# A change to a kernel

A Trainium2 kernel in raw Bass. Each change is traced through the code before it is run; then its result is given, and at the end why.

## The inputs

From the reference program:

~~~python
kernel_name = 'mk_flamingo_gated_d1_seqx_r4_45ef9e'
~~~

The reference program's inputs, by name, type and shape:

~~~text
x: float32 [4, 512, 512]
ctx_1024: float32 [4, 512, 256]
g_xattn: float32 [1]
g_ffn: float32 [1]
L0_xattn_in_proj_w: float32 [512, 256]
L0_xattn_conv_w: float32 [512, 1, 4]
L0_xattn_conv_b: float32 [512]
L0_xattn_x_proj_w: float32 [48, 512]
L0_xattn_dt_proj_w: float32 [512, 16]
L0_xattn_dt_proj_b: float32 [512]
L0_xattn_A_log: float32 [512, 16]
L0_xattn_D: float32 [512]
L0_ffn_w1: float32 [2048, 512]
L0_ffn_w2: float32 [2048, 512]
L0_ffn_w3: float32 [512, 2048]
~~~

## The kernel

This version passes the check below. Parts that the changes do not touch are left out, as marked.

~~~python
from contextlib import ExitStack
import concourse.bass as bass
from concourse import mybir
from concourse.alu_op_type import AluOpType as ALU
ACT = mybir.ActivationFunctionType
AX = mybir.AxisListType
F32 = mybir.dt.float32
BF16 = mybir.dt.bfloat16
F8 = mybir.dt.float8e4
F16 = mybir.dt.float16
P = 128
NB, L, DM = 4, 512, 512
DC = 256
NS, RANK = 16, 16
NE = DM // P
KC = DC // P
FF = 2048
KF = FF // P
NCH = FF // 512
TAPS = 4
WCOLS = DM * FF // P
GN = 2
STEPS = NS // GN
PER = NE * STEPS
ALL = NB * PER
NH = 6
LEAD = 4
MAGIC = 12582912.0
# ... lines 29 to 34 stand in the diff
NW = 3 * WCOLS // WC
SPLIT = (2, 3)
HALF = L // 2
END = 13
SLOTS = ALL - LEAD + 1
TILE = (38, 44, 50, 56, 70, 76, 82, 88, 94, 100, 106, 112, 118, 124, 130, 136)
def tile_slot(i):
    return TILE[i]
# ... lines 43 to 47 left out
class Line:
# ... lines 49 to 51 left out
    def did(self, ins, mark=None):
        ins.then_inc(self.sem, self.step)
        self.n += self.step
        if mark is not None:
            self.at[mark] = self.n
    def now(self):
        return self.sem, self.n
    def of(self, mark):
        return self.sem, self.at[mark] if self.known else self.at.get(mark, self.step)
def build(nc, book, x, ctx_t, in_w, xp_w, dt_w, weights, consts, out):
    u_dram = nc.dram_tensor("u_scratch", [NB, P, NE, L], F32).ap()
    xd_dram = nc.dram_tensor("xd_scratch", [NB, ROWS, L], F32).ap()
    with ExitStack() as ctx:
        def sb(name, shape, dt=F32):
            return ctx.enter_context(nc.sbuf_tensor(name, shape, dt))
# ... lines 67 to 70 left out
        def loads(name):
            return Line(sem("d_" + name), book, name, 16)
        wqa = sb("wq", [P, 12288])
        bb, cc = sb("bb", [P, NS, L]), sb("cc", [P, NS, L])
        hh = [sb(f"hh{i}", [P, GN, L]) for i in range(NH)]
        pair_a = sb("pair", [P, 6, L])
        xin, gbuf = sb("xin", [P, NE, L]), sb("gbuf", [P, NE, L])
        stage_a = sb("stage", [P, WC])
        room = sb("room", [P, 6912])
        cst = sb("cst", [P, 96])
        ident, ones = sb("ident", [P, P]), sb("ones", [P, P])
        diag_d = sb("diag_d", [P, NE, P])
# ... lines 83 to 88 stand in the diff
        def view(of, at, *shape):
            n = 1
            for m in shape:
                n *= m
            v = of[:, at:at + n]
            if len(shape) == 2:
                v = v.rearrange("p (a b) -> p a b", a=shape[0])
            if len(shape) == 3:
                v = v.rearrange("p (a b c) -> p a b c", a=shape[0], b=shape[1])
            return v
        wq = wqa[:, 0:3 * WCOLS // 4].bitcast(F8).rearrange("p (a b) -> p a b", a=3)
        u_s = view(wqa, 4096, NE, L)
        xd, xdt = view(wqa, 8192, 512), view(wqa, 8704, 512)
        xpad0 = [view(wqa, 4096 + 516 * e, 516) for e in range(NE)]
        acc0 = [view(stage_a, 512 * e, 512) for e in range(NE)]
        dt2, u2, du2 = [[pair_a[:, 2 * i, :], pair_a[:, 2 * i + 1, :],
                         view(wqa, 9216 + 1024 * i, L), view(wqa, 9728 + 1024 * i, L)] for i in range(3)]
        spare = view(hh[NH - 2].rearrange("p a b -> p (a b)"), 0, 512)
        pick = view(hh[NH - 1].rearrange("p a b -> p (a b)"), 0, NB, P)
        ctx_sb = [view(room, 0, KC, L), view(wqa, 7168, KC, L)]
        ipw = view(room, 1024, KC, DM)
        diag_w = view(room, 2048, NE, TAPS, P)
        xpad = [view(room, 4096 + 516 * i, 516) for i in range(2)]
        vbuf = [view(room, 5128 + 512 * i, 512) for i in range(2)]
        x2 = [view(room, 0, NE, L), view(stage_a, 0, NE, L)]
# ... lines 114 to 121 stand in the diff
                 view(room, 2048, WC), view(room, 4096, WC), view(wqa, 3 * WCOLS // 4, WC)]
        cw = cst[:, 0:16].rearrange("p (e k) -> p e k", e=NE)
        cb, dskip = cst[:, 16:20], cst[:, 24:28]
# ... lines 125 to 134 left out
        wsum, wtot, wmean, winv = small(NW), small(3), small(3), small(3)
# ... lines 136 to 145 left out
        d_const, d_in, d_x = loads("consts"), loads("in"), loads("x")
        d_w = [loads("in_w_first"), loads("in_w_rest")]
        d_ctx0 = [loads("ctx_first"), loads("ctx_second")]
        d_ctx = [loads("ctx_even"), loads("ctx_odd")]
        d_u = [loads("u_even"), loads("u_odd")]
        d_stage = [loads(f"stage{i}") for i in range(6)]
        d_bw, d_dt = loads("bw"), loads("dt_rows")
# ... lines 153 to 158 stand in the diff
        FV, FA, FP = line("front_vector"), line("front_scalar"), line("front_tensor")
        GV, GA, GP = line("softplus_vector"), line("softplus_scalar"), line("dt_proj_tensor")
        HA = line("state_scalar")
        CV = line("vector_products")
        BV, BP = line("first_products"), line("first_rows_of_b")
        ZV, ZA, ZG, ZP = line("z_vector"), line("z_scalar"), line("z_pool"), line("z_tensor")
        WV, WA, WP = line("weight_vector"), line("weight_scalar"), line("weight_tensor")
        YV, YA = line("y_vector"), line("y_scalar")
        MV, MA, MP, MG = line("mlp_vector"), line("mlp_scalar"), line("mlp_tensor"), line("mlp_pool")
        hl = sb("hl", [P, NE, NS])
        heads = sb("heads", [P, GN])
        zero4 = sb("zero4", [P, 4])
# ... lines 171 to 185 left out
        def in_proj(pe, b, e, bank):
            for k in range(KC):
                if b == 0 and e == 0:
                    pe.wait_ge(*d_ctx0[k].of("all"))
                mm = pe.matmul(bank[:, :], ipw[:, k, e * P:(e + 1) * P], ctx_sb[b % 2][:, k, :],
                               start=(k == 0), stop=(k == KC - 1))
            FP.did(mm, ("in", b, e))
        def x_proj(pe, b, e):
            pe.wait_ge(*(FV if b else FA).of(("u", b, e)))
            if b > 1 and e == 0:
                pe.wait_ge(*FA.of(("xd", b - 1)))
                if b == NB - 1:
                    pe.wait_ge(*WV.of("mean"))
            elif b and e == 0:
                pe.wait_ge(*GV.of(("du", NE - 1)))
            mm = pe.matmul(bank_t[0:ROWS, :], xpw[:, e, :], u_at(b, e), start=(e == 0), stop=(e == NE - 1))
# ... lines 202 to 205 left out
        def dt_proj(pe, g):
# ... lines 207 to 214 left out
            elif g % 2 == 0:
# ... lines 216 to 221 left out
                if n > 3:
                    pe.wait_ge(*MV.of(("g", tile_before(n), NCH - 1)))
            else:
# ... lines 225 to 228 left out
                else:
                    pe.wait_ge(*MV.of(("h", tile_before(n), NCH - 1)))
            if b in SPLIT:
                h, p = g // 2 % 2, g % 2
                for j in range(2):
                    q = 2 * p + j
                    mm = pe.matmul(dt_bank(g)[:, HALF * j:HALF * (j + 1)], dtw[:, q * P:(q + 1) * P],
                                   rows[:, HALF * h:HALF * (h + 1)], start=True, stop=True)
            else:
                q = g % NE
                mm = pe.matmul(dt_bank(g)[:, :], dtw[:, q * P:(q + 1) * P], rows[:, :],
# ... lines 240 to 247 left out
        def conv_tensor(pe, b, e):
            pe.wait_ge(*FA.of(("ev", b, e)))
            if b == 1 and e == 0:
                pe.wait_ge(*PV.of("diag_w"))
                pe.wait_ge(*GV.of(("du", 1)))
            for k in range(TAPS):
                mm = pe.matmul(conv_bank(e)[:, :], diag_w[:, e, k, :], xpad[e % 2][:, k:k + L],
# ... lines 255 to 278 left out
        def spread_tensor(pe, n):
            if n == 0:
                pe.wait_ge(*PV.of("pick"))
# ... lines 282 to 294 left out
        def first_front_scalar(act):
            for e in range(NE):
                act.wait_ge(*FP.of(("in", 0, e)))
                if e == 0:
                    act.wait_ge(*PV.of("half"))
# ... lines 300 to 369 left out
        def variance_scalar(act):
            act.wait_ge(*ZV.of("rows"))
            act.wait_ge(*PV.of("consts"))
            ZA.did(act.activation(rstd_h, xmv[:, :, 1], ACT.Identity, bias=eps), "var")
        def z_scales(act, b):
# ... lines 375 to 381 left out
            act.wait_ge(*ZA.now())
# ... lines 383 to 386 left out
        def z_turn_slot(i):
            b, q = i // NE, i % NE
            return z_slot(i) + (1 if b == 0 else 2)
        def z_turned_by(i):
            return i - NE if i < NE * (NB - 1) else i - NE + 1
        def z_turned_in(i):
            return i + NE if i < 2 * NE else i + NE - 1 if 2 * NE < i < 3 * NE + 1 else None
# ... lines 394 to 402 left out
        def z_scalar(act, i):
# ... lines 404 to 408 left out
            else:
# ... lines 410 to 414 left out
                else:
                    act.wait_ge(*MV.of(("g", z_turned_by(i) - 1, NCH - 1)))
            act.wait_ge(*ZA.of(("scales", b)))
# ... lines 418 to 422 left out
        def z_vector(v, i):
            v.wait_ge(*ZA.of(("z", i)))
            ZV.did(v.scalar_tensor_tensor(out=z_at(i), in0=(bank_a if i >= NE else bank_b)[:, :], scalar=1.0,
                                          in1=z_at(i), op0=ALU.add, op1=ALU.mult), ("zz", i))
        def z_turn_tensor(pe, i):
# ... lines 428 to 431 left out
            elif b == 0:
                pe.wait_ge(*YV.of(("p", i - 1)))
            else:
                pe.wait_ge(*MA.of(("xqT", z_turned_by(i))))
            for c in range(NE):
                mm = pe.transpose(bank_t[:, c * P:(c + 1) * P], z_at(i)[:, c * P:(c + 1) * P], ident[:, :])
            ZP.did(mm, ("zt", i))
        def z_turn_scalar(act, i):
            act.wait_ge(*ZP.of(("zt", i)))
            if i == NE:
                act.wait_ge(*WV.of("gx"))
            ZA.did(act.activation(gbuf[:, i % NE, :], bank_t[:, :], ACT.Identity, scale=gx_h), ("gT", i))
        def columns(of, q):
# ... lines 445 to 450 left out
        def y_first(v, g):
# ... lines 452 to 455 left out
            v.wait_ge(*YV.now())
            YV.did(v.tensor_tensor(columns(x2[0], g), by_rows(bank_t[:, :]), columns(xin, g), ALU.add), ("p", g))
        def gate(v, g):
            b, q = g // NE, g % NE
            v.wait_ge(s_sum, STEPS * (g + 1))
            v.wait_ge(*ZA.of(("gT", g)))
            YV.did(v.tensor_tensor(bank_y[:, :], bank_y[:, :], gbuf[:, q, :], ALU.mult))
            if b in SPLIT:
# ... lines 464 to 467 left out
                v.wait_ge(*YV.now())
# ... lines 469 to 473 left out
            if g == NE:
                v.wait_ge(*WA.of(("sign", NW - 1)))
            v.wait_ge(*YV.now())
            YV.did(v.tensor_tensor(columns(x2[b % 2], q), by_rows(bank_y[:, :]), columns(xin, q), ALU.add), ("y", g))
        def x_done(i):
            b = i // NE
            if b == 0:
                return YV.of(("p", NE - 1))
            return YV.of(("y", NE * b + (1 if b in SPLIT and i % NE < 2 else NE - 1)))
# ... lines 483 to 494 left out
        def weight_sum(act, i):
            s = stage[sum_stage(i)]
            act.wait_ge(*d_stage[sum_stage(i)].of(("sum", i)))
            WA.did(act.activation(s, s, ACT.Abs, accum_out=wsum[:, i:i + 1]), ("sum", i))
        def weight_sum_vector(v, i):
            v.wait_ge(*d_stage[sum_stage(i)].of(("sum", i)))
            WV.did(v.tensor_reduce(wsum[:, i:i + 1], stage[sum_stage(i)], AX.X, ALU.add, apply_absolute_value=True),
                   ("sum", i))
        def weight_total(pe):
            pe.wait_ge(*WA.of(("sum", NW - 2)))
# ... lines 505 to 510 stand in the diff
            v.wait_ge(*WV.now())
            for m in range(3):
# ... lines 513 to 518 stand in the diff
            WV.did(v.tensor_scalar(m1, wmean[:, 0:1], 1e-5 / 127.0, None, ALU.mult))
            WV.did(v.tensor_scalar(m2, wmean[:, 1:2], 1e-5 / 127.0, None, ALU.mult))
            WV.did(v.tensor_scalar(m12h, wmean[:, 0:1], wmean[:, 1:2], 0.5e-10 / (127.0 * 127.0), ALU.mult, ALU.mult))
            WV.did(v.tensor_scalar(g3d, wmean[:, 2:3], gates[:, 1:2], 1.0 / 127.0, ALU.mult, ALU.mult))
            v.wait_ge(*WV.now())
        def weight_round(v, i, k):
# ... lines 525 to 527 left out
            WV.did(v.scalar_tensor_tensor(out=s, in0=s, scalar=winv[:, i // 4:i // 4 + 1],
# ... lines 529 to 532 left out
        def weight_round_scalar(act, i):
            s = stage[round_stage(i)]
            act.wait_ge(*d_stage[round_stage(i)].of(("round", i)))
            act.wait_ge(*WV.of("gx"))
            WA.did(act.activation(s, s, ACT.Identity, bias=magic, scale=winv[:, i // 4:i // 4 + 1]), ("round", i))
        def weight_sign(act, i):
            act.wait_ge(*(WA if rounded_by_scalar(i) else WV).of(("round", i)))
            if i == 4:
                act.wait_ge(*WA.of(("sign", 3)))
# ... lines 542 to 572 left out
        def exp(act, k, parts=(0, 1)):
            b, q, s = where(k)
            g = k // STEPS
            if 0 in parts:
                if k < 2:
                    act.wait_ge(*PV.of("zeros"))
# ... lines 579 to 582 left out
                else:
                    act.wait_ge(s_scan, k - 1)
                if k == 0:
                    act.wait_ge(*PV.of("a_neg"))
# ... lines 587 to 606 left out
        def keep_state(act, k):
            if split(k) and where_split(k)[1] == 0:
# ... lines 609 to 611 left out
                else:
                    act.wait_ge(s_scan, k + 1)
                state = flat(dbank[k % 2] if c_by_vector(k) else hh[k % NH])
                HA.did(act.activation(hl[:, q, n:n + 4], quarters(state)[:, :, HALF - 1], ACT.Copy), k)
        def scan(v, k):
# ... lines 617 to 631 left out
            ins.then_inc(s_scan, 1)
# ... lines 633 to 638 left out
        def times_c_vector(v, k):
            b, q, s = where(k)
            v.wait_ge(s_scan, k + 1)
# ... lines 642 to 654 left out
        def times_c(g_, k):
            b, q, s = where(k)
            g_.wait_ge(s_scan, k + 1)
# ... lines 658 to 673 left out
        def sums(pe, k):
            b, q, s = where(k)
            g = k // STEPS
            if s == 0:
                if g > NE:
                    pe.wait_ge(*YV.of(("y", g - 1)))
                elif g:
                    pe.wait_ge(*YA.of(("y", g - 1)))
                else:
                    pe.wait_ge(*PV.of("diag_d"))
# ... lines 684 to 688 left out
                for c in range(NE):
                    d = 2 * (q % 2) + c // 2 if split(k) else q
                    mm = pe.matmul(bank_y[:, c * P:(c + 1) * P], u2[g % 4][:, c * P:(c + 1) * P], diag_d[:, d, :],
                                   start=(c == 0), stop=False, skip_group_check=True)
                mm.then_inc(s_seed, 1)
# ... lines 694 to 699 left out
            for j in range(2 * NE // parts):
                for c in range(parts):
                    at = (j * parts + c) * P
                    mm = pe.matmul(bank_y[:, (first + c) * P:(first + c + 1) * P], flat(hh[k % NH])[:, at:at + P],
                                   ident[:, :], start=False, stop=(s == STEPS - 1 and at == 7 * P),
                                   is_transpose=True, skip_group_check=True)
            mm.then_inc(s_sum, 1)
        w1q = wq[:, 0, :].rearrange("p (k n) -> p k n", k=NE)
        w2q = wq[:, 1, :].rearrange("p (k n) -> p k n", k=NE)
        w3q = wq[:, 2, :].rearrange("p (k n) -> p k n", k=KF)
# ... lines 710 to 715 stand in the diff
            return bank[:, :].bitcast(F16)
        def bank_x(i):
            return bank_y if i > END else bank_t
        def bank_h(i, r):
            if i == LAST:
                return (bank_t, bank_y, dbank[1][:, 0, :], dbank[0][:, 0, :])[r]
            return dbank[1][:, 0, :] if i >= END - 1 and r else bank_t
        def h16_at(i, half):
            return h_at(i)[:, 2 * half, :].bitcast(F16)
        def hq_part(i, r):
            n = 4 if i == LAST else 8
            return n, (h_at(i)[:, r, 0:256].bitcast(F16) if i == LAST else h16_at(i, r))
        def bank_g(i):
            return dbank[1][:, 1, :] if i >= END - 1 else bank_t
        def h_at(i):
            return hbuf[i % 2]
        def turned(i):
            return tile_slot(i) + 8
        def x2_at(i):
            return x2[i // NE % 2][:, i % NE, :]
        def stats_vector(v, i):
            t = i % NE
            v.wait_ge(*x_done(i))
            MV.did(v.bn_stats(st6[:, t, :], x2_at(i)), ("st", i))
        def aggr_vector(v, i):
# ... lines 741 to 746 stand in the diff
            if i == 0:
                act.wait_ge(*PV.of("consts"))
            MA.did(act.activation(v1[:, t:t + n], mv[:, t:t + n, 1], ACT.Identity, bias=tiny, scale=1e-10 * (1.0 + 1e-6)),
                   ("v1", i))
            MA.did(act.activation(nm[:, t:t + n], mv[:, t:t + n, 0], ACT.Copy, scale=-1.0))
            act.wait_ge(*x_done(i))
# ... lines 753 to 756 left out
        def cfac_pool(g_, i, n):
            t = i % NE
            g_.wait_ge(*MA.of(("v1", i)))
            MG.did(g_.tensor_tensor(cfac[:, t:t + n], v1[:, t:t + n], nhalf[:, 0:n], ALU.pow), ("cfac", i))
        def rows_vector(v, i, n):
# ... lines 762 to 766 left out
            v.wait_ge(*MG.of(("cfac", i)))
# ... lines 768 to 774 left out
        def rows_scalar(act, i, n):
            c = slice(i % NE, i % NE + n)
            act.wait_ge(*MV.of(("amx", i + n - 1)))
            if i == 0:
                act.wait_ge(*WV.of("gx"))
            if at_end(i):
                MA.did(act.activation(sah[:, c], amx[:, c], ACT.Copy, scale=m1), ("sah", i))
                MA.did(act.activation(kk[:, c], amx[:, c], ACT.Copy, scale=m2))
            else:
                act.activation(sah[:, c], amx[:, c], ACT.Copy, scale=m1h)
                MA.did(act.activation(asq[:, c], amx[:, c], ACT.Square), ("sah", i + n - 1))
                act.wait_ge(*MA.now())
                MA.did(act.activation(kk[:, c], asq[:, c], ACT.Copy, scale=m12h))
# ... lines 788 to 795 left out
        def xt_tensor(pe, i):
            pe.wait_ge(*MA.of(("xr", i)))
            if i == END + 1:
                pe.wait_ge(*x_done(i))
# ... lines 800 to 807 stand in the diff
                pe.wait_ge(*ZA.of(("gT", z_turned_in(i - 1))))
            else:
                pe.wait_ge(*MV.of(("out", i - 2)))
            for k in range(NE):
                mm = pe.transpose(half_words(bank_x(i))[:, k * P:(k + 1) * P], xr16[:, k * P:(k + 1) * P], ident16[:, :])
            MP.did(mm, ("xT", i))
        def xqt_scalar(act, i):
            act.wait_ge(*MP.of(("xT", i)))
            MA.did(act.activation(xqT[i % 2].rearrange("p a b -> p (a b)"), half_words(bank_x(i))[:, 0:512], ACT.Identity,
                                  bias=nmagic16), ("xqT", i))
        def chunk_before(i, c):
            if i == END and c == 1:
                return (-1, 0)
# ... lines 821 to 828 stand in the diff
                    pe.wait_ge(*WA.of(("sign", 7)))
                if z_turned_in(i) is not None:
                    pe.wait_ge(*ZV.of(("zz", z_turned_in(i))))
                if i <= END and pair_before(i) is not None:
# ... lines 833 to 841 stand in the diff
                               start=(k == 0), stop=(k == NE - 1))
            MP.did(mm, ("a", i, c))
        def b_tensor(pe, i, c):
            b_, before = bank_ab(i, c)[1], chunk_before(i, c)
            if before[0] >= 0:
                pe.wait_ge(*MV.of(("h", *before)))
            for k in range(NE):
                mm = pe.matmul(b_[:, :], xqT[i % 2][:, k, :], w2q[:, k, c * 512:(c + 1) * 512],
                               start=(k == 0), stop=(k == NE - 1))
            MP.did(mm, ("b", i, c))
        def ab_tensor(pe, i, c):
            a_tensor(pe, i, c)
# ... lines 854 to 860 stand in the diff
        def gated_vector(v, i, c):
            a, b_ = bank_ab(i, c)
            v.wait_ge(*MA.of(("th", i, c)))
            if not at_end(i):
# ... lines 865 to 867 left out
            v.wait_ge(*MP.of(("b", i, c)))
            if i == 0 and c == 0:
                v.wait_ge(*WA.of(("sign", 10)))
            MV.did(v.tensor_tensor(h_at(i)[:, c, :], th[c % 2], b_[:, :], ALU.mult), ("h", i, c))
        def square_scalar(act, i, c):
            act.wait_ge(*MV.of(("h", i, c)))
            MA.did(act.activation(view(room, 4096, 1024), h_at(i)[:, c - 1:c + 1, :].rearrange("p a b -> p (a b)"),
# ... lines 875 to 885 left out
        def square_end(act, i, c):
# ... lines 887 to 889 left out
            else:
                act.wait_ge(s_sum, ALL - LEAD)
# ... lines 892 to 905 left out
        def scales_vector(v, i, part):
            t = i % NE
            if part == 0:
                v.wait_ge(*MV.of(("peak", i, NCH - 1 if at_end(i) else 1)))
# ... lines 910 to 915 left out
            if part == 1:
                v.wait_ge(*MG.of(("rh", i)))
# ... lines 918 to 924 left out
        def hq_scalar(act, i, half):
# ... lines 926 to 928 left out
            MA.did(act.activation(h16_at(i, half), h, ACT.Identity, bias=magic16, scale=csh), ("hq", i, half))
        def rh_pool(g_, i):
            g_.wait_ge(*MA.of(("v2", i)))
            MG.did(g_.tensor_tensor(rh, v2_at(i), nhalf[:, 0:1], ALU.pow), ("rh", i))
        def hq_pool(g_, i, half):
# ... lines 934 to 936 left out
            MG.did(g_.tensor_scalar(h16_at(i, half), h, csh, MAGIC16, ALU.mult, ALU.add), ("hq", i, half))
        def hq_last(eng, line, i, c):
            eng.wait_ge(*MV.of(("csh", i)))
            h, to = h_at(i)[:, c, :], hq_part(i, c)[1]
            if c < 2:
# ... lines 942 to 947 stand in the diff
                if r == 0:
                    pe.wait_ge(*turned_by(i - 1, 0).of(("hqT", i - 1, 0)))
                elif r == 1:
                    pe.wait_ge(*MA.of(("xqT", i)))
                elif r == 2:
                    pe.wait_ge(*turned_by(i - 1, 1).of(("hqT", i - 1, 1)))
# ... lines 954 to 973 stand in the diff
            for j in range(n):
                mm = pe.transpose(half_words(bank_h(i, r))[:, j * P:(j + 1) * P], rows[:, j * P:(j + 1) * P], ident16[:, :])
            MP.did(mm, ("hT", i, r))
        def turned_by(i, r):
            return MV if (i, r) in ((END - 1, 1), (LAST - 1, 1), (LAST, 2), (LAST, 3)) else MA
        def hqt_part(i, r):
            n = hq_part(i, r)[0]
            return (hqT[:, n * r:n * (r + 1), :].rearrange("p a b -> p (a b)"),
                    half_words(bank_h(i, r))[:, 0:n * P])
        def hqt_scalar(act, i, r):
            act.wait_ge(*MP.of(("hT", i, r)))
            if r == 0 and i:
                act.wait_ge(*MP.of(("o", i - 1)))
            to, rows = hqt_part(i, r)
            MA.did(act.activation(to, rows, ACT.Identity, bias=nmagic16), ("hqT", i, r))
        def hqt_vector(v, i, r):
            v.wait_ge(*MP.of(("hT", i, r)))
            v.wait_ge(*MP.of(("o", i - 1)))
# ... lines 992 to 1010 stand in the diff
            t = i % NE
            v.wait_ge(*MP.of(("o", i)))
            MV.did(v.scalar_tensor_tensor(out=x2_at(i), in0=bank_g(i)[:, :], scalar=fin[i % 2], in1=x2_at(i),
# ... lines 1014 to 1019 left out
        with nc.Block() as block:
            @block.sync
            def _(sp):
# ... lines 1023 to 1097 left out
                for k in range(SLOTS):
# ... lines 1099 to 1111 left out
                    for i in range(NW):
                        if k == ((4, 5, 7)[i] if i < 3 else sum_slot(i - 3) + 1):
                            if i < 3:
                                sp.wait_ge(*ZV.of(("rows", 4 * i + 7)))
                            elif (i - 3) % 2:
                                sp.wait_ge(*WV.of(("sum", i - 3)))
                            else:
                                sp.wait_ge(*WA.of(("sum", i - 3)))
                            load_stage(sum_stage(i), weight_part(i), ("sum", i))
                        before = place_before(i)
                        if k == (sum_slot(11 - i) + 1 if i < 2 else FRONT[NB - 1] + 6 if i == 4 else FRONT[NB - 1] + 1 + i if 5 < i < 8
                                 else sign_slot(before) + 1):
                            if i == 0:
                                sp.wait_ge(*WV.of(("sum", NW - 1)))
                            elif i == 1:
                                sp.wait_ge(*WA.of(("sum", NW - 2)))
                            elif i == 4:
                                sp.wait_ge(*FP.of(("in", NB - 1, NE - 1)))
                            elif i == 6:
                                sp.wait_ge(*FP.of(("conv", NB - 1, NE - 1)))
                            elif i == 7:
                                sp.wait_ge(*FV.of(("u", NB - 1, NE - 1)))
                            else:
                                sp.wait_ge(*WA.of(("sign", before)))
                            load_stage(round_stage(i), weight_part(i), ("round", i))
                    for b in range(1, NB):
# ... lines 1138 to 1140 left out
                            if k == last_use(b - 1, s) + 1:
                                load_cc(b, s)
                        if k == PER * b + 1:
# ... lines 1144 to 1149 stand in the diff
                    store_out(i)
                for t in range(NE):
                    sp.wait_ge(*d_out[t].of(NE * (NB - 1) + t))
            @block.gpsimd
            def _(g_):
# ... lines 1155 to 1165 left out
                PG.did(g_.memset(ones[:, :], 1.0), "ones")
                for k in range(2, LEAD):
                    times_b(g_, k)
                for k in range(0, 38):
# ... lines 1170 to 1176 left out
                    if k == 10:
                        g_.wait_ge(*ZA.of("var"))
                        g_.wait_ge(*PV.of("consts"))
# ... lines 1180 to 1219 left out
            def _(act):
# ... lines 1221 to 1235 left out
                for k in range(0, 38):
                    if k + LEAD - 2 < ALL:
                        keep_state(act, k + LEAD - 2)
                    for i in range(NW):
                        if k == round_slot(i) and rounded_by_scalar(i):
                            weight_round_scalar(act, i)
                    if k + LEAD < ALL:
# ... lines 1243 to 1252 left out
                    for i in range(NW):
# ... lines 1254 to 1256 left out
                        if k == FRONT[b] + 9:
                            x_dbl_scalar(act, b)
                    for n in PAIR:
# ... lines 1260 to 1265 stand in the diff
                    for b in range(NB):
                        if k == (13, 34, 66, 94)[b]:
                            z_scales(act, b)
# ... lines 1269 to 1279 left out
                    for i in range(0, NW, 2):
                        if k == sum_slot(i):
                            weight_sum(act, i)
                for k in range(38, 80):
                    for i in range(END):
                        c = k - tile_slot(i) - 1
                        if 0 <= c < NCH:
# ... lines 1287 to 1300 stand in the diff
                    for i in range(END + 1):
                        if k == tile_slot(i) - 2:
                            xr_scalar(act, i)
# ... lines 1304 to 1317 left out
                    for i in TILES:
                        if i >= NE and k == z_turn_slot(i):
# ... lines 1320 to 1331 left out
                for k in range(80, SLOTS):
# ... lines 1333 to 1335 left out
                    for i in range(END):
                        c = k - tile_slot(i) - 1
                        if 0 <= c < NCH:
                            tanh_scalar(act, i, c)
                    if k + LEAD < ALL:
                        exp(act, k + LEAD)
                    if k + LEAD - 2 < ALL:
# ... lines 1343 to 1348 left out
                            dt_scalar(act, 2 * n)
                            dt_scalar(act, 2 * n + 1)
                    for i in range(END):
# ... lines 1352 to 1363 stand in the diff
                            if first + n > END:
                                rows_scalar(act, END, 1)
                    for i in range(END):
# ... lines 1367 to 1374 left out
                    for i in TILES:
                        if i >= NE and k == z_turn_slot(i):
# ... lines 1377 to 1384 left out
                hqt_scalar(act, 12, 0)
# ... lines 1386 to 1420 left out
            def _(pe):
                pe.wait_ge(*PV.of("spare"))
# ... lines 1423 to 1431 left out
                for e in range(NE):
                    if e == 0:
                        front_tensor(pe, 1, FRONT[1])
                    if e == 2:
                        warm(pe, 1, bank_b)
# ... lines 1437 to 1442 left out
                for k in range(0, 38):
# ... lines 1444 to 1446 left out
                    if 0 <= k - 1 < ALL:
# ... lines 1448 to 1451 left out
                            dt_proj(pe, 2 * n + 1)
                    for b in (1, 2, 3):
                        front_tensor(pe, b, k)
# ... lines 1455 to 1460 stand in the diff
                for k in range(38, 80):
                    if 0 <= k - 1 < ALL:
                        sums(pe, k - 1)
                    for i in range(END + 1):
# ... lines 1465 to 1481 stand in the diff
                            dt_proj(pe, 2 * n + 1)
                    for i in range(END + 1):
                        c = k - tile_slot(i)
                        if 0 <= c < NCH:
# ... lines 1486 to 1489 left out
                    for i in range(END + 1):
                        c = k - tile_slot(i)
                        if 0 <= c < NCH:
                            b_tensor(pe, i, c)
                for k in range(80, SLOTS):
                    if 0 <= k - 1 < ALL:
                        sums(pe, k - 1)
                    for n in PAIR:
# ... lines 1498 to 1509 stand in the diff
                    for i in range(END + 1):
                        if k == tile_slot(i) - 1:
                            xt_tensor(pe, i)
                    for i in TILES:
                        if k == z_turn_slot(i):
                            z_turn_tensor(pe, i)
                    for i in range(END + 1):
                        c = k - tile_slot(i)
                        if 0 <= c < NCH:
# ... lines 1519 to 1522 left out
                    for i in range(END + 1):
                        c = k - tile_slot(i)
                        if 0 <= c < NCH:
# ... lines 1526 to 1531 left out
                ht_tensor(pe, 12, 0)
# ... lines 1533 to 1554 left out
                ht_tensor(pe, 15, 0)
                ht_tensor(pe, 15, 1)
                ht_tensor(pe, 15, 3)
                out_tensor(pe, 15, (0, 2, 1, 3))
            @block.vector
            def _(v):
                PV.did(v.memset(spare[:, :], 0.5), "spare")
                v.memset(magic, MAGIC)
                v.memset(nmagic, -MAGIC)
                v.memset(magic16, MAGIC16)
                v.memset(nmagic16, -MAGIC16)
# ... lines 1566 to 1568 left out
                PV.did(v.memset(nhalf, -0.5), "consts")
# ... lines 1570 to 1572 left out
                for bank in dbank:
                    v.memset(bank[:, 0, 0:1], MAGIC)
                    PV.did(v.memset(bank[:, 1, 0:1], 0.0), "zeros")
                v.wait_ge(*d_const.of("all"))
                PV.did(v.tensor_scalar(cst[:, 0:20], cst[:, 0:20], 0.5, None, ALU.mult), "half")
# ... lines 1578 to 1583 stand in the diff
                v.wait_ge(*PV.now())
                for e in (0, 1):
                    for j in range(TAPS):
                        PV.did(v.tensor_scalar(diag_w[:, e, j, :], ident[:, :], cw[:, e, j:j + 1], None, ALU.mult),
                               "diag_w")
                first_front_vector(v)
                for n in range(2 * GN):
                    at = RANK + n
                    PV.did(v.tensor_copy(pick[:, n, :], ident[:, at:at + 1].to_broadcast([P, P])), "pick")
                for e in (2, 3):
                    for j in range(TAPS):
                        PV.did(v.tensor_scalar(diag_w[:, e, j, :], ident[:, :], cw[:, e, j:j + 1], None, ALU.mult),
# ... lines 1596 to 1604 left out
                for k in range(0, 38):
                    if k + LEAD - 1 < ALL:
# ... lines 1607 to 1801 left out
~~~

## The check

Each version is built for the chip and then run in the instruction-level simulator with its race detector on. The run must end, and the outputs must be finite and agree with the reference within bounds. A version can fail by a data race, a semaphore race, a deadlock, NaN or inf, wrong values, a read of memory that it has not written, or a refusal by the build. The simulator fills memory that was never written with NaN and refuses most reads of bytes that still belong to an earlier tile.

## Change 1, to the kernel above

~~~diff
--- before.py
+++ after.py
@@ -29,6 +29,7 @@
 MAGIC16 = 1536.0
 FRONT = {1: -1, 2: 8, 3: 17}
 TOTAL = 19
+SUMS = 36
 PAIR = {2: 25, 3: 37, 4: 49, 5: 64, 6: 87, 7: 99}
 ROWS = RANK + 2 * NS
 WC = 2048
@@ -83,6 +84,7 @@
         dtw, xpw = sb("dtw", [P, DM]), sb("xpw", [P, NE, ROWS])
         sm = sb("sm", [P, 282])
         ident16 = sb("ident16", [P, P], F16)
+        ones16 = sb("ones16", [P, 1], F16)
         dbank = [ctx.enter_context(nc.psum_tensor(f"da{i}", [P, GN, L], F32)) for i in range(2)]
         bank_y, bank_a, bank_b, bank_t = [ctx.enter_context(nc.psum_tensor(f"bank_{n}", [P, 512], F32))
                                           for n in "yabt"]
@@ -114,8 +116,11 @@
         hbuf = [view(room, 2048, NCH, 512), view(wqa, 3 * WCOLS // 4, NCH, 512)]
         th = [view(room, 4096 + 512 * i, 512) for i in range(2)]
         hqT = view(room, 5120, 1024).bitcast(BF16).rearrange("p (a b) -> p a b", a=KF)
+        hqT16 = view(room, 5120, 1024).bitcast(F16).rearrange("p (a b) -> p a b", a=KF)
         xr = view(room, 6144, 512)
         xr16 = view(room, 6144, 256).bitcast(F16)
+        w3sum = view(room, 6400, 256).bitcast(F16)[0:1, :]
+        offset = ones[0:1, 0:P // 2].bitcast(F16)
         xqT = [view(room, 6656, 256).bitcast(BF16).rearrange("p (a b) -> p a b", a=NE),
                sb("xqT1", [P, NE, P], BF16)[:, :, :]]
         stage = [stage_a[:, :], view(wqa, 0, WC), view(wqa, WC, WC),
@@ -153,6 +158,7 @@
         d_uw = [loads("uw_first"), loads("uw_last")]
         d_bb, d_cc = [loads(f"bb{s}") for s in range(STEPS)], [loads(f"cc{s}") for s in range(STEPS)]
         d_out = [loads(f"out{t}") for t in range(NE)]
+        d_turn = loads("turned_h")
         s_m1, s_exp, s_scan, s_m2, s_sum, s_seed = (
             sem("s_m1"), sem("s_exp"), sem("s_scan"), sem("s_m2"), sem("s_sum"), sem("s_seed"))
         PV, PA, PG = line("prep_vector"), line("prep_scalar"), line("prep_pool")
@@ -505,6 +511,16 @@
             pe.wait_ge(*WV.of(("sum", NW - 1)))
             pe.wait_ge(*FA.of(("xd", NB - 2)))
             WP.did(pe.matmul(bank_t[:, 0:NW], ones[:, :], wsum, start=True, stop=True), "total")
+        def column_sums(pe):
+            pe.wait_ge(*WA.of(("sign", NW - 1)))
+            pe.wait_ge(*YV.of(("p", NE - 1)))
+            pe.wait_ge(*PV.of("ident16"))
+            for f in range(KF):
+                mm = pe.matmul(bank_t[0:1, :], ones16[:, :], w3q[:, f, :], start=(f == 0), stop=(f == KF - 1))
+            WP.did(mm, "columns")
+        def column_sums_scalar(act):
+            act.wait_ge(*WP.of("columns"))
+            WA.did(act.activation(w3sum, bank_t[0:1, :], ACT.Copy), "columns")
         def weight_mean(v):
             v.wait_ge(*WP.of("total"))
             WV.did(v.reduce_sum(wtot, bank_t[:, 0:NW].rearrange("p (a b) -> p a b", a=3), AX.X), "mean")
@@ -513,6 +529,7 @@
                 WV.did(v.tensor_scalar(wmean[:, m:m + 1], wtot[:, m:m + 1], 1.0 / (DM * FF), 1e-5, ALU.mult, ALU.max))
             v.wait_ge(*WV.now())
             WV.did(v.reciprocal(winv, wmean))
+            WV.did(v.memset(offset, -MAGIC16), "offset")
             v.wait_ge(*PA.of("gates"))
             WV.did(v.tensor_scalar(gx_h, gates[:, 0:1], 0.5, None, ALU.mult), "gx")
             WV.did(v.tensor_scalar(m1h, wmean[:, 0:1], 0.5e-5 / 127.0, None, ALU.mult))
@@ -710,6 +727,8 @@
         def at_end(i):
             return i >= END
         def bank_ab(i, c):
+            if by_dma(i) and c % 2:
+                return bank_t, bank_b
             return (dbank[0][:, 0, :], dbank[0][:, 1, :]) if at_end(i) and c % 2 else (bank_a, bank_b)
         LAST = NB * NE - 1
         def half_words(bank):
@@ -741,6 +760,8 @@
             t = i % NE
             v.wait_ge(*MV.of(("st", i)))
             MV.did(v.bn_aggr(mv[:, t, :], st6[:, t, :]), ("mv", i))
+        def by_dma(i):
+            return i < END - 1
         def center_scalar(act, i, n):
             t = i % NE
             act.wait_ge(*MV.of(("mv", i + n - 1)))
@@ -800,8 +821,7 @@
             elif i > END:
                 pe.wait_ge(*MA.of(("xqT", i - 1)))
             elif i == 0:
-                pe.wait_ge(*x_done(i))
-                pe.wait_ge(*PV.of("ident16"))
+                pe.wait_ge(*WA.of("columns"))
             elif i == NE:
                 pe.wait_ge(*MV.of(("out", i - 1)))
             elif i == 1 or i == NE + 1:
@@ -821,8 +841,15 @@
             if at_end(i):
                 return (i, c - 2) if c >= 2 else (i - 1, c + 2) if i > END else (i - 1, NCH - 1)
             return (i, c - 1) if c else (i - 1, NCH - 1)
+        def a_before(i, c):
+            if by_dma(i):
+                return (i, c - 2) if c >= 2 else (i - 1, 2) if c == 0 else None
+            return chunk_before(i, c)
         def a_tensor(pe, i, c):
-            a, before = bank_ab(i, c)[0], chunk_before(i, c)
+            a, before = bank_ab(i, c)[0], a_before(i, c)
+            if by_dma(i) and c == 1:
+                j = max(j for j in range(NE, 4 * NE) if z_turn_slot(j) < tile_slot(i) + 1)
+                pe.wait_ge(*ZA.of(("gT", j)))
             if c == 0:
                 pe.wait_ge(*MA.of(("xqT", i)))
                 if i == 0:
@@ -833,9 +860,9 @@
                     pe.wait_ge(*GV.of(("du", 2 * pair_before(i) + 1)))
             if i == END and c == 1:
                 pe.wait_ge(s_scan, ALL - 1)
-            if before[0] >= 0 and at_end(before[0]):
+            if before is not None and before[0] >= 0 and at_end(before[0]):
                 pe.wait_ge(*MA.of(("th", *before)))
-            elif before[0] >= 0:
+            elif before is not None and before[0] >= 0:
                 pe.wait_ge(*MV.of(("g", *before)))
             for k in range(NE):
                 mm = pe.matmul(a[:, :], xqT[i % 2][:, k, :], w1q[:, k, c * 512:(c + 1) * 512],
@@ -854,7 +881,7 @@
             b_tensor(pe, i, c)
         def tanh_scalar(act, i, c):
             act.wait_ge(*MP.of(("a", i, c)))
-            if at_end(i if c >= 2 else i - 1):
+            if c >= 2 or i:
                 act.wait_ge(*MV.of(("h", i, c - 2) if c >= 2 else ("h", i - 1, c + 2)))
             MA.did(act.activation(th[c % 2], bank_ab(i, c)[0][:, :], ACT.Silu if at_end(i) else ACT.Tanh,
                                   scale=sah[:, i % NE:i % NE + 1]), ("th", i, c))
@@ -942,6 +969,12 @@
                 line.did(eng.activation(to, h, ACT.Identity, bias=magic16, scale=csh), ("hq", i, c))
             else:
                 line.did(eng.tensor_scalar(to, h, csh, MAGIC16, ALU.mult, ALU.add), ("hq", i, c))
+        def turn_by_dma(sp, i):
+            for r in range(2):
+                sp.wait_ge(*MA.of(("hq", i, r)))
+                if r == 0 and i:
+                    sp.wait_ge(*MP.of(("o", i - 1)))
+                d_turn.did(sp.dma_start_transpose(hqT16[:, 8 * r:8 * r + 8, :], h16_at(i, r)), ("hqT", i, r))
         def ht_tensor(pe, i, r):
             if i == LAST:
                 pe.wait_ge(*(MA if r < 2 else MG).of(("hq", i, r)))
@@ -954,20 +987,11 @@
                 else:
                     pe.wait_ge(*MA.of(("th", i, 3)))
             else:
-                pe.wait_ge(*(MG if at_end(i) or i == END - 1 and r else MA).of(("hq", i, r)))
+                pe.wait_ge(*(MG if at_end(i) or r else MA).of(("hq", i, r)))
                 if i >= END:
                     pe.wait_ge(*turned_by(i - 1, r).of(("hqT", i - 1, r)))
-                elif i == END - 1:
-                    if r:
-                        pe.wait_ge(s_scan, ALL)
-                    else:
-                        pe.wait_ge(*MA.of(("xqT", i + 1)))
                 elif r:
-                    pe.wait_ge(*MA.of(("hqT", i, 0)))
-                elif i == NE - 1:
-                    pe.wait_ge(*MV.of(("out", i - 1)))
-                elif z_turned_in(i + 1) is not None:
-                    pe.wait_ge(*ZA.of(("gT", z_turned_in(i + 1))))
+                    pe.wait_ge(s_scan, ALL)
                 else:
                     pe.wait_ge(*MA.of(("xqT", i + 1)))
             n, rows = hq_part(i, r)
@@ -992,19 +1016,26 @@
             to, rows = hqt_part(i, r)
             MV.did(v.tensor_scalar(to, rows, -MAGIC16, None, ALU.add), ("hqT", i, r))
         def out_tensor(pe, i, groups=range(NCH)):
-            if i == 0:
-                pe.wait_ge(*WA.of(("sign", NW - 1)))
             if i >= END and 0 in groups:
                 pe.wait_ge(*MV.of(("out", i - 1)))
-            if i < END - 1:
-                pe.wait_ge(*MA.of(("hqT", i, 1)))
+            if by_dma(i) and 0 in groups:
+                pe.wait_ge(*ZA.of(("gT", max(j for j in range(NE, 4 * NE) if z_turn_slot(j) < turned(i) + 2))))
+                if tile_slot(i + 1) - 1 < turned(i) + 2:
+                    pe.wait_ge(*MA.of(("xqT", i + 1)))
+                    if by_dma(i + 1):
+                        pe.wait_ge(*MV.of(("g", i + 1, NCH - 1)))
+                pe.wait_ge(*WV.of("offset"))
+                pe.matmul(bank_g(i)[:, :], offset, w3sum, start=True, stop=False)
             for g in groups:
-                if i == LAST:
+                if by_dma(i):
+                    pe.wait_ge(*d_turn.of(("hqT", i, g // 2)))
+                elif i == LAST:
                     pe.wait_ge(*turned_by(i, g).of(("hqT", i, g)))
-                elif i >= END - 1 and g % 2 == 0:
+                elif g % 2 == 0:
                     pe.wait_ge(*turned_by(i, g // 2).of(("hqT", i, g // 2)))
                 for f in range(4 * g, 4 * g + 4):
-                    mm = pe.matmul(bank_g(i)[:, :], hqT[:, f, :], w3q[:, f, :], start=(f == 0), stop=(f == KF - 1))
+                    mm = pe.matmul(bank_g(i)[:, :], (hqT16 if by_dma(i) else hqT)[:, f, :], w3q[:, f, :],
+                                   start=(f == 0 and not by_dma(i)), stop=(f == KF - 1))
             if g == NCH - 1:
                 MP.did(mm, ("o", i))
         def out_vector(v, i):
@@ -1144,6 +1175,8 @@
                             sp.wait_ge(*x_done(NE * b - 1))
                             d_x.did(sp.dma_start(xin[:, :, :], x_rows(b)), b)
                     for i in range(END - 1):
+                        if k == turned(i):
+                            turn_by_dma(sp, i)
                         if k == turned(i) + 3:
                             store_out(i)
                 for i in range(END - 1, NB * NE):
@@ -1260,6 +1293,8 @@
                         if k == PAIR[n]:
                             dt_scalar(act, 2 * n)
                             dt_scalar(act, 2 * n + 1)
+                    if k == SUMS:
+                        column_sums_scalar(act)
                     for i in range(END + 1):
                         if k == tile_slot(i) - 2:
                             xr_scalar(act, i)
@@ -1287,14 +1322,8 @@
                             tanh_scalar(act, i, c)
                     if k + LEAD - 2 < ALL:
                         keep_state(act, k + LEAD - 2)
-                    for i in range(END - 1):
-                        if k == tile_slot(i) + 9:
-                            hqt_scalar(act, i, 1)
                     if k + LEAD < ALL:
                         exp(act, k + LEAD)
-                    for i in range(END - 1):
-                        if k == tile_slot(i) + 8:
-                            hqt_scalar(act, i, 0)
                     for first, n, done in TURNS:
                         if k == done + 3:
                             center_scalar(act, first, n)
@@ -1352,12 +1381,6 @@
                         if k == tile_slot(i) + 7:
                             hq_scalar(act, i, 0)
                             hq_scalar(act, i, 1)
-                    for i in range(END - 1):
-                        if k == tile_slot(i) + 9:
-                            hqt_scalar(act, i, 1)
-                    for i in range(END - 1):
-                        if k == tile_slot(i) + 8:
-                            hqt_scalar(act, i, 0)
                     for first, n, done in TURNS:
                         if k == done + 5:
                             rows_scalar(act, first, min(n, END - first))
@@ -1455,6 +1478,8 @@
                     if k == TOTAL:
                         pe.wait_ge(*PG.of("ones"))
                         weight_total(pe)
+                    if k == SUMS:
+                        column_sums(pe)
                     for i in TILES:
                         if k == z_turn_slot(i):
                             z_turn_tensor(pe, i)
@@ -1465,17 +1490,11 @@
                         if k == tile_slot(i) - 1:
                             xt_tensor(pe, i)
                     for i in range(END - 1):
-                        if k == tile_slot(i) + 9:
-                            ht_tensor(pe, i, 1)
-                    for i in range(END - 1):
                         if k == tile_slot(i) + 10:
                             out_tensor(pe, i, (0, 1))
                     for i in TILES:
                         if k == z_turn_slot(i):
                             z_turn_tensor(pe, i)
-                    for i in range(END - 1):
-                        if k == tile_slot(i) + 8:
-                            ht_tensor(pe, i, 0)
                     for n in PAIR:
                         if k == PAIR[n]:
                             dt_proj(pe, 2 * n)
@@ -1498,12 +1517,6 @@
                         if k == PAIR[n]:
                             dt_proj(pe, 2 * n)
                             dt_proj(pe, 2 * n + 1)
-                    for i in range(END - 1):
-                        if k == tile_slot(i) + 9:
-                            ht_tensor(pe, i, 1)
-                    for i in range(END - 1):
-                        if k == tile_slot(i) + 8:
-                            ht_tensor(pe, i, 0)
                     for i in range(END - 1):
                         if k == tile_slot(i) + 10:
                             out_tensor(pe, i, (0, 1))
@@ -1578,6 +1591,7 @@
                 v.wait_ge(*PA.of("a"))
                 PV.did(v.tensor_scalar(a_neg, a_neg, -1.0, None, ALU.mult), "a_neg")
                 v.wait_ge(*PG.of("ident"))
+                v.memset(ones16[:, :], 1.0)
                 PV.did(v.tensor_copy(ident16[:, :], ident[:, :]), "ident16")
                 for e in range(NE):
                     PV.did(v.tensor_scalar(diag_d[:, e, :], ident[:, :], dskip[:, e:e + 1], None, ALU.mult), "diag_d")
~~~

### Trace

1. Hunks in diff order.
- SUMS = 36.
- `ones16`, an SBUF tensor [P,1] F16.
- `hqT16`: F16 view of room 5120..6144. `w3sum`: room 6400..6656, partition 0. `offset`: `ones` partition 0, first 64 words.
- `d_turn`, one DMA semaphore.
- `column_sums` (bank_t, row 0) and its scalar copy; memset of `offset`.
- `bank_ab`: odd chunks of tiles 0..11 use bank_t.
- `by_dma`, i < 12. `xt_tensor` for tile 0 waits for "columns".
- `a_before` and a gT wait in `a_tensor`. `tanh_scalar` waits on h for more tiles.
- `turn_by_dma` on SP. `ht_tensor` keeps tiles 12..15 only.
- `out_tensor`: offset matmul, d_turn waits, F16 operand.
- SP, scalar and tensor loops: DMA turns and column sums added, old turns of tiles 0..11 removed. `ones16` memset.

2. Is the arithmetic right? `hq_scalar` writes `bias=magic16, scale=csh`, so each F16 word is 1536 + q. F16 has step 1 from 1024 to 2048, so q survives. The matmul yields sum(q·w) + 1536·sum(w), and the first matmul adds -1536·`w3sum`. With signs of magnitude 1, a column sum lies within 2048, exact in F16, and 1536·2048 is about 3.1 million, exact in fp32. Wrong values do not follow.

3. Are the shapes legal? `h16_at` is one pair of 512-word rows as F16: [128,1024]. The destination `hqT16[:, 8*r:8*r+8, :]` is [128,8,128]. Two bytes, 128 partitions, SBUF destination and SP issue meet the constraints on DMA transposes. `offset` is [1,128] and `w3sum` [1,512], so the output is [128,512], one bank. All transposing DMAs shown are on the SP queue.

4. Who writes the new constants? `ones16` is memset before `ident16` on the same engine, and `column_sums` waits `PV.of("ident16")`. The memset carries no increment of its own; the following copy does, and VectorE is a strict FIFO. `offset` overwrites part of `ones` after `v.wait_ge(*WP.of("total"))`, which follows the matmul reading `ones`. Another reader of `ones` in omitted lines cannot be judged. `w3sum` is written before `xt_tensor(0)` by the "columns" wait. `xr` spans 6144..6656 and overlaps it; `xr16` ends at 6400. Any writer of the full `xr` is left out.

5. Does `hqT` at room 5120 still hold a stage when tile 0's DMA writes? `hq(0,0)` descends from xT(0), which waits "columns", which waits `sign NW-1`. That closes the stage overlap, and also the wait removed from `out_tensor`. For later tiles SP waits `MP.of(("o", i - 1))`, so the previous product has been read.

6. Trace bank_t for tile 0. Slots: xt at 37, chunks at 38..41, xt(1) at 43. a(0,1) and a(0,3) now land in bank_t. a(0,1) waits for gT of the last earlier turn; a(0,3) waits g(0,1) through `a_before`. Then xt(1) rewrites bank_t, and its branch `elif i == 1 or i == NE + 1` waits gT(z_turned_in(0)) = gT(4), besides xr(1). Neither names g(0,3), whose vector read of bank_t comes after th(0,3). xr(1) is on the scalar queue at slot 42, after tanh(0,3), so the scalar read is plausibly behind it, the vector read not by any printed line. sums(42) sits before xt(1) and might carry vector progress; the lines placing g and the vector products are left out. Tile 5 has the same branch, with gT(8). This is an open possible race.

7. Middle trip: xt(2) waits `MV.of(("out", 0))`. out(0) follows o(0), whose first matmul waits `g(1, 3)` because tile_slot(1)-1 = 43 < 48. bank_t is then covered. Tile 3: tile_slot(4)-1 = 69 is not below turned(3)+2 = 60, so no such wait; `dt_proj(pe, 10)` at slot 64 has already waited g(3,3). Last, tile 11: tile_slot(12)-1 = 117, turned(11)+2 = 122-(6)+... must be corrected in the next step.

8. Correction: tile_slot(11) = 112, turned = 120, and 120+2 = 122. 117 < 122, so out waits xqT(12); `by_dma(12)` is false and tile 12 keeps bank_a for a, so no g wait is needed.

9. Could the new waits lock? out(i) on PE waits g(i+1,3), whose a and b matmuls were issued at tile_slot(i+1)+3, while out is at +4. SP waits hq(i,r), then o(i-1), issued earlier on PE. No cycle appears in the printed lines.

10. Now the d_turn semaphore. `turn_by_dma` for tile 0 at slot 46: wait hq(0,0), issue DMA r=0 with +16; wait hq(0,1), issue DMA r=1 with +16 on the same semaphore. Both hq halves are issued back to back on the scalar queue at slot 45. SP has no wait for DMA 0's completion before it issues DMA 1. PE at slot 48 waits `d_turn.of(("hqT", 0, 0))` = 16 for groups 0 and 1, then 32 for groups 2 and 3. Tile 6: waits of 208 and 224; tile 11: 368 and 384.

11. Does the queue order the two completions? The Trainium skill, DMA: Bandwidth & Descriptors, says that completion is not FIFO per issuing engine, and that two DMAs in flight sharing one semaphore let a wait for the first be met by increments of the second. With value 16, eight engine increments from each DMA suffice, while half of hqT16[:,0:8,:] is missing. PE then reads words that the transpose is still writing. Between tiles the pair is separate: SP waits o(i-1), which implies both earlier DMAs reached 32·i. So the fault lies in each pair's first wait only. Several of the unchanged loads use separate lines: `d_u` even and odd, `d_stage` six, `d_out` four. No printed wait removes this overlap.

12. Weighing. The shared d_turn count is ambiguous on every tile 0..11, from slot 46, and closed by no printed line. The bank_t rewrite by xt(1) at slot 43 is earlier but depends on omitted vector placement. The forecast is a semaphore race at the wait for the first half of a turned tile; a data race on bank_t is second. If the checker treats one queue's completions as ordered, the version could pass.

Verdict before the run: it fails with a semaphore race (chance of passing: 32 in 100).

### Result

The version failed with a data race.

~~~text
PsumBankConflict: PSUM bank conflict (core 0): PE WRITE(bank_t) and the earlier DVE READ(bank_t) both use PSUM bank 7, partitions 0-31, and nothing orders them: the earlier instruction is DVE instruction #227 and engine PE is only synchronized with DVE instructions through #226.
Prior Instruction I-5874 : DVE TensorScalarPtr wait:S[s_mlp_scalar]>=14 out=[dt.float32@room_set+4608:[[6912, 128], [1, 512]]] in=[dt.float32@room_set+4608:[[6912, 128], [1, 512]], 1, dt.float32@bank_t_set:[[512, 128], [1, 512]]] op0=AluOpType.add reverse0=False op1=AluOpType.mult reverse1=False apply_transpose=False is_tensor_scalar_addr=False is_scalar_tensor_tensor=True is_tensor_tensor_scan=False negate_second_output=False  update:S[s_mlp_vector]++1
Current Instruction I-3311 :  PE Matmult wait:S[s_z_scalar]>=11 out=[dt.float16@bank_t_set:[[1024, 128], [1, 128]]] in=[dt.float16@ident16_set:[[128, 128], [1, 128]], dt.float16@room_set+12288:[[13824, 128], [1, 128]]] start_tensor_calc=True stop_tensor_calc=True is_transpose=True tile_size=(128, 128) tile_position=(0, 0) 
~~~

## Trying a fix

Step 6: xt(1), the PE transpose of `xr16` (room+12288), waits only z_scalar 11; DVE #227 reads bank_t for g(0,3), th at room+4608. Tile 5 repeats it. Related: out(3)'s offset matmul lost its printed out(2) wait. Steps 10 and 11: `d_turn` halves share one semaphore.

~~~diff
--- before.py
+++ after.py
@@ -159,5 +159,5 @@
         d_bb, d_cc = [loads(f"bb{s}") for s in range(STEPS)], [loads(f"cc{s}") for s in range(STEPS)]
         d_out = [loads(f"out{t}") for t in range(NE)]
-        d_turn = loads("turned_h")
+        d_turn = [loads(f"turned_h{r}") for r in range(2)]
         s_m1, s_exp, s_scan, s_m2, s_sum, s_seed = (
             sem("s_m1"), sem("s_exp"), sem("s_scan"), sem("s_m2"), sem("s_sum"), sem("s_seed"))
@@ -827,4 +827,5 @@
             elif i == 1 or i == NE + 1:
                 pe.wait_ge(*ZA.of(("gT", z_turned_in(i - 1))))
+                pe.wait_ge(*MV.of(("g", i - 1, NCH - 1)))
             else:
                 pe.wait_ge(*MV.of(("out", i - 2)))
@@ -975,5 +976,5 @@
                 if r == 0 and i:
                     sp.wait_ge(*MP.of(("o", i - 1)))
-                d_turn.did(sp.dma_start_transpose(hqT16[:, 8 * r:8 * r + 8, :], h16_at(i, r)), ("hqT", i, r))
+                d_turn[r].did(sp.dma_start_transpose(hqT16[:, 8 * r:8 * r + 8, :], h16_at(i, r)), ("hqT", i, r))
         def ht_tensor(pe, i, r):
             if i == LAST:
@@ -1017,5 +1018,5 @@
             MV.did(v.tensor_scalar(to, rows, -MAGIC16, None, ALU.add), ("hqT", i, r))
         def out_tensor(pe, i, groups=range(NCH)):
-            if i >= END and 0 in groups:
+            if (i >= END or i == NE - 1) and 0 in groups:
                 pe.wait_ge(*MV.of(("out", i - 1)))
             if by_dma(i) and 0 in groups:
@@ -1029,5 +1030,5 @@
             for g in groups:
                 if by_dma(i):
-                    pe.wait_ge(*d_turn.of(("hqT", i, g // 2)))
+                    pe.wait_ge(*d_turn[g // 2].of(("hqT", i, g // 2)))
                 elif i == LAST:
                     pe.wait_ge(*turned_by(i, g).of(("hqT", i, g)))
~~~

The transposes of tiles 1 and 5 now follow the last vector read of bank_t, and the first product of tile 3 follows out(2). Each half has its own count, reused only after the product that waited for it. One more semaphore is taken. The new waits name work whose tensor inputs were issued earlier, so a deadlock is unlikely. Left-out users of the full `xr` or of `ones` could still expose a fault that the first one hid. Chance of passing: 66 in 100.

The patched version passed the check.

The run confirms the three edits together; none was tested alone, and the patched version was not run on a chip. The patch cures the fault, giving up any overlap of xt(1) and xt(5) with the last gate product before them. "waits only z_scalar 11" is false: `xt_tensor` also waits `MA.of(("xr", i))`. The out(2) wait stood in `ht_tensor` and is likely surplus, since sums(64) already waits y(7), probably a later vector product.

## Why change 1 failed

The skill page on PSUM decides the case: a TensorE write and a VectorE read of one bank and quadrant need an order.

Before the change the branch for tiles 1 and 5 was safe from this, because the gate products of tiles below END read `bank_a` and `bank_b`. On a chip the overlap is harmful: the page gives `PSUM_COLLISION`, status 1004 and mostly wrong data for the reader.

The trace in hindsight. Step 6 reached the fault, naming xt(1), the missing g(0,3) and the same branch at tile 5, but left it "an open possible race". Step 12 then ranked it below the `d_turn` count, assuming that omitted lines might order it, although slot 43 comes before slot 46. The printed evidence was `a_before`, which covers only g(0, 1), and `b_tensor(0, 3)`, which waits only for h(0, 2). The `i == NE` branch and the final `else` branch of `xt_tensor` wait for an "out", and the new `out_tensor` adds `("g", i + 1, NCH - 1)` by name for this same reuse.

Steps 10 and 11 hold by the DMA page: two transposes in flight share one semaphore. The second one's increments are ordered neither after the wait for the first nor after the increments which that wait counts. That fault alone was not run; the first run reported the bank conflict. The patched version does not have it, since `d_turn[r]` gives each half its own semaphore.

Step 7 gives turned(3)+2 as 60; it is 56+8+2 = 66. 69 is still not below it, so the conclusion stands. Its broken sum for tile 11 was put right in step 8. Step 3 calls `h16_at` one pair of 512-word rows; `h_at(i)[:, 2 * half, :].bitcast(F16)` is a single 512-word row seen as 1024 F16 elements, so the shape [128,1024] that the step uses is right.

To carry over. To carry over, for the rule between engines: when a change moves matmul results into a PSUM bank that already has other users, list for each new reader every later access to that bank and quadrant by another engine, reads included, and find for each an order after that reader: for example a wait that names it, or a wait for work that is itself ordered after it, as "out" is for tile 2. The new writes need the same order after the bank's old readers. A wait that served the bank's old reader does not by itself cover the new one.
